# A change to a kernel

A Trainium2 kernel in Tile. Each change is traced through the code before it is run; then its result is given, and at the end why.

## The reference

~~~python
import numpy as np
import jax
import jax.numpy as jnp
def _softmax(x, axis=-1):
    return jax.nn.softmax(x, axis=axis)
def _gelu(x):
    return jax.nn.gelu(x, approximate=True)
def _silu(x):
    return jax.nn.silu(x)
def _sigmoid(x):
    return jax.nn.sigmoid(x)
def _layernorm(x, axis=-1, eps=1e-05):
    m = jnp.mean(x, axis=axis, keepdims=True)
    v = jnp.var(x, axis=axis, keepdims=True)
    return (x - m) / jnp.sqrt(v + eps)
def _scatter_add(tgt, idx, src, axis=0):
    return tgt.at[idx].add(src)
def _segment_sum(src, seg, n):
    return jax.ops.segment_sum(src, seg, n)
kernel_name = 'mk_prb_d1_jaxref_r4_d96c4e'
def setup_inputs(seed: int=0):
    np.random.seed(seed)
    _w = jnp.asarray
    def _L0_attn_setup():
        import jax, jax.numpy as jnp
        import numpy as np
        D_MODEL = 256
        B, S = (4, 1024)
        def _linear_scan(x_scan, a):
            def combine(l, r):
                al, xl = l
                ar, xr = r
                return (al * ar, ar * xl + xr)
            _, h = jax.lax.associative_scan(combine, (a, x_scan), axis=1)
            return h
        key = jax.random.key(seed)
        ks = jax.random.split(key, 4)
        scale = 1.0 / np.sqrt(D_MODEL)
        return {'x': jax.random.normal(ks[0], (B, S, D_MODEL), dtype=jnp.float32), 'Wg': jax.random.normal(ks[1], (D_MODEL, D_MODEL), dtype=jnp.float32) * scale, 'bg': jnp.zeros((D_MODEL,), dtype=jnp.float32), 'Wv': jax.random.normal(ks[2], (D_MODEL, D_MODEL), dtype=jnp.float32) * scale, 'bv': jnp.zeros((D_MODEL,), dtype=jnp.float32), 'Wd': jax.random.normal(ks[3], (D_MODEL, D_MODEL), dtype=jnp.float32) * scale, 'bd': jnp.ones((D_MODEL,), dtype=jnp.float32)}
    _L0_attn_in = _L0_attn_setup()
    def _L0_ffn_setup():
        import jax, jax.numpy as jnp
        import numpy as np
        B, S, D, E, TOP_K = (2, 256, 256, 8, 2)
        H = 4 * D
        key = jax.random.key(seed)
        ks = jax.random.split(key, 12)
        sc = 0.02
        return {'x': jax.random.normal(ks[0], (B, S, D), jnp.float32), 'Wg': jax.random.normal(ks[1], (E, D), jnp.float32) * sc, 'bg': jnp.zeros((E,), jnp.float32), 'bias': jnp.zeros((E,), jnp.float32), 'W1': jax.random.normal(ks[2], (E, H, D), jnp.float32) * sc, 'b1': jnp.zeros((E, H), jnp.float32), 'W2': jax.random.normal(ks[3], (E, D, H), jnp.float32) * sc, 'b2': jnp.zeros((E, D), jnp.float32), 'Ws1': jax.random.normal(ks[4], (H, D), jnp.float32) * sc, 'bs1': jnp.zeros((H,), jnp.float32), 'Ws2': jax.random.normal(ks[5], (D, H), jnp.float32) * sc, 'bs2': jnp.zeros((D,), jnp.float32)}
    _L0_ffn_in = _L0_ffn_setup()
    _d = {'L0_attn_x': _L0_attn_in['x'], 'L0_attn_Wg': _L0_attn_in['Wg'], 'L0_attn_bg': _L0_attn_in['bg'], 'L0_attn_Wv': _L0_attn_in['Wv'], 'L0_attn_bv': _L0_attn_in['bv'], 'L0_attn_Wd': _L0_attn_in['Wd'], 'L0_attn_bd': _L0_attn_in['bd'], 'L0_ffn_Wg': _L0_ffn_in['Wg'], 'L0_ffn_bg': _L0_ffn_in['bg'], 'L0_ffn_bias': _L0_ffn_in['bias'], 'L0_ffn_W1': _L0_ffn_in['W1'], 'L0_ffn_b1': _L0_ffn_in['b1'], 'L0_ffn_W2': _L0_ffn_in['W2'], 'L0_ffn_b2': _L0_ffn_in['b2'], 'L0_ffn_Ws1': _L0_ffn_in['Ws1'], 'L0_ffn_bs1': _L0_ffn_in['bs1'], 'L0_ffn_Ws2': _L0_ffn_in['Ws2'], 'L0_ffn_bs2': _L0_ffn_in['bs2']}
    _x0 = _d['L0_attn_x']
    _d['L0_attn_x'] = jax.random.normal(jax.random.fold_in(jax.random.key(seed), 1), (8, 512, 256), dtype=_x0.dtype)
    del _x0
    return _d
def reference(L0_attn_x, L0_attn_Wg, L0_attn_bg, L0_attn_Wv, L0_attn_bv, L0_attn_Wd, L0_attn_bd, L0_ffn_Wg, L0_ffn_bg, L0_ffn_bias, L0_ffn_W1, L0_ffn_b1, L0_ffn_W2, L0_ffn_b2, L0_ffn_Ws1, L0_ffn_bs1, L0_ffn_Ws2, L0_ffn_bs2):
    def _L0_attn_ref(x, Wg, bg, Wv, bv, Wd, bd):
        import jax, jax.numpy as jnp
        import numpy as np
        D_MODEL = 256
        B, S = (4, 1024)
        def _linear_scan(x_scan, a):
            def combine(l, r):
                al, xl = l
                ar, xr = r
                return (al * ar, ar * xl + xr)
            _, h = jax.lax.associative_scan(combine, (a, x_scan), axis=1)
            return h
        g = jnp.einsum('bsd,de->bse', x, Wg) + bg
        v = jnp.einsum('bsd,de->bse', x, Wv) + bv
        d = jnp.einsum('bsd,de->bse', x, Wd) + bd
        x_scan = jax.nn.sigmoid(g) * jnp.tanh(v)
        a = 0.001 + 0.998 * jax.nn.sigmoid(d)
        return _linear_scan(x_scan, a)
    def _L0_ffn_ref(x, Wg, bg, bias, W1, b1, W2, b2, Ws1, bs1, Ws2, bs2):
        import jax, jax.numpy as jnp
        import numpy as np
        B, S, D, E, TOP_K = (2, 256, 256, 8, 2)
        H = 4 * D
        b, s, d = x.shape
        xf = x.reshape(-1, d)
        T = xf.shape[0]
        scores = jax.nn.sigmoid(xf @ Wg.T + bg + bias)
        top_scores, top_idx = jax.lax.top_k(scores, TOP_K)
        weights = jnp.zeros((T, E), scores.dtype)
        weights = weights.at[jnp.arange(T)[:, None], top_idx].add(top_scores)
        h = jax.nn.gelu(jnp.einsum('td,ehd->teh', xf, W1) + b1, approximate=False)
        eo = jnp.einsum('teh,edh->ted', h, W2) + b2
        combined = jnp.einsum('ted,te->td', eo, weights)
        shared = jax.nn.gelu(xf @ Ws1.T + bs1, approximate=False) @ Ws2.T + bs2
        return (shared + combined).reshape(b, s, d)
    x = L0_attn_x
    xn = _layernorm(x, axis=-1)
    x = x + _L0_attn_ref(xn, L0_attn_Wg, L0_attn_bg, L0_attn_Wv, L0_attn_bv, L0_attn_Wd, L0_attn_bd) + _L0_ffn_ref(xn, L0_ffn_Wg, L0_ffn_bg, L0_ffn_bias, L0_ffn_W1, L0_ffn_b1, L0_ffn_W2, L0_ffn_b2, L0_ffn_Ws1, L0_ffn_bs1, L0_ffn_Ws2, L0_ffn_bs2)
    return x
_drawn_inputs = setup_inputs
def setup_inputs(seed=0):
    import zlib
    import numpy as np
    out = dict(_drawn_inputs(seed))
    spreads = {'L0_attn_bg': (0.0, 0.471),
     'L0_attn_bv': (0.0, 0.1),
     'L0_attn_bd': (1.0, 0.2),
     'L0_ffn_bg': (0.0, 0.1),
     'L0_ffn_bias': (0.0, 0.1),
     'L0_ffn_b1': (0.0, 0.31),
     'L0_ffn_b2': (0.0, 0.1),
     'L0_ffn_bs1': (0.0, 0.268),
     'L0_ffn_bs2': (0.0, 0.1)}
    factors = {}
    for name, (base, spread) in spreads.items():
        noise = np.random.default_rng([zlib.crc32(name.encode()), seed]).standard_normal(out[name].shape)
        drawn = base * np.exp(spread * noise) if base else spread * noise
        out[name] = jnp.asarray(drawn.astype(out[name].dtype))
    for name, factor in factors.items():
        out[name] = (out[name] * factor).astype(out[name].dtype)
    return out
~~~

## The kernel

This version passes the check below.

~~~python
from contextlib import ExitStack
import concourse.bass as bass
import concourse.tile as tile
from concourse import mybir
from concourse.masks import make_identity, make_upper_triangular
from concourse._compat import with_exitstack
F32 = mybir.dt.float32
FR = mybir.dt.float32r
I32 = mybir.dt.int32
AF = mybir.ActivationFunctionType
ALU = mybir.AluOpType
AX = mybir.AxisListType
PSUM = bass.MemoryType.PSUM
DRAM = bass.MemoryType.DRAM
P = 128
D = 256
KD = D // P
B = 8
S = 512
T = B * S
NT = T // P
TB = S // P
E = 8
H = 1024
MH = H // P
ST = 256
SH = ST // P
SHIFT = 8
NJ = 2 * T // ST + E - 1
NS = NJ * ST
NSH = T // ST
WF = 4 * H
EPS = 1e-5
N_BEFORE = 7
class InOrder:
    def __init__(self, tc, engine):
        self.tc, self.engine = tc, engine
    def __getattr__(self, name):
        op = getattr(self.engine, name)
        def call(*args, **kwargs):
            return self.tc.keep_in_program_order(op(*args, **kwargs))
        return call
@with_exitstack
def scan_moe_kernel(ctx, tc, x, wa, ba, wg, gb, wcat, b2, out):
    nc = tc.nc
    pe, dve, act, pool, sp = (
        InOrder(tc, e) for e in (nc.tensor, nc.vector, nc.scalar, nc.gpsimd, nc.sync)
    )
    cst = ctx.enter_context(tc.tile_pool(name="cst", bufs=1))
    s8 = ctx.enter_context(tc.tile_pool(name="s8", bufs=4))
    s4 = ctx.enter_context(tc.tile_pool(name="s4", bufs=13))
    s2 = ctx.enter_context(tc.tile_pool(name="s2", bufs=8))
    s1 = ctx.enter_context(tc.tile_pool(name="s1", bufs=3))
    small = ctx.enter_context(tc.tile_pool(name="small", bufs=4))
    ps_t = ctx.enter_context(tc.tile_pool(name="ps_t", bufs=2, space=PSUM))
    ps_h = ctx.enter_context(tc.tile_pool(name="ps_h", bufs=4, space=PSUM))
    ps_y = ctx.enter_context(tc.tile_pool(name="ps_y", bufs=2, space=PSUM))
    dr = ctx.enter_context(tc.tile_pool(name="dr", bufs=1, space=DRAM))
    def t8(name, tag):
        return s8.tile([P, 2, 1024], FR, tag=tag, name=name)
    def t4(name, dt=F32):
        return s4.tile([P, 1024], dt, tag="s4", name=name)
    def t2(name, dt=F32):
        return s2.tile([P, 512], dt, tag="s2", name=name)
    def tp(name):
        return ps_t.tile([P, 512], F32, tag="tp", name=name)
    def hp(name):
        return ps_h.tile([P, 512], F32, tag="hp", name=name)
    def yp(name):
        return ps_y.tile([P, 512], F32, tag="yp", name=name)
    xnd = dr.tile([T, D], F32, name="xnd")
    tab = dr.tile([P, NS // P], I32, name="tab")
    yg = dr.tile([NS, D], F32, name="yg")
    xts = [dr.tile([P, 2, KD, ST], F32, name=f"xts{t}") for t in range(NSH)]
    def split(hl, raw, n=1024):
        act.copy(hl[:, 0, :n], raw[:, :n])
        dve.tensor_tensor(hl[:, 1, :n], raw[:, :n], hl[:, 0, :n].bitcast(F32), ALU.subtract)
    xacc = cst.tile([P, NT, D], F32, name="xacc")
    xv = x.rearrange("(i p) d -> p i d", p=P)
    def load_x(b):
        sp.dma_start(xacc[:, b * TB : (b + 1) * TB, :], xv[:, b * TB : (b + 1) * TB, :])
    def load_w(name, src, raws):
        for c in range(4):
            raw = t4(f"raw{name}_{c}")
            sp.dma_start(raw, src(c * 1024, (c + 1) * 1024))
            raws[c] = raw
        b1 = small.tile([P, MH], F32, tag="b1", name=f"b1{name}")
        sp.dma_start(b1, src(WF, WF + MH))
        return b1
    def shared_src(a, b):
        return wcat[E, :, a:b]
    load_x(0)
    wgp = cst.tile([P, KD, P], F32, name="wgp")
    pool.memset(wgp, 0.0)
    act.dma_start(wgp[:, :, :E], wg.rearrange("p (k e) -> p k e", k=KD))
    gbr = cst.tile([P, 2, E], F32, name="gbr")
    act.dma_start(gbr, gb.partition_broadcast(P))
    bat = cst.tile([P, 4 * KD], F32, name="bat")
    act.dma_start(bat, ba)
    wa_raw = [t4("wa_raw0"), t4("wa_raw1")]
    for n in range(2):
        sp.dma_start(wa_raw[n][:, :768], wa[:, n * 768 : (n + 1) * 768])
    for b in range(1, B):
        load_x(b)
    epst = cst.tile([P, 1], F32, name="epst")
    pool.memset(epst, EPS)
    ident = cst.tile([P, P], F32, name="ident")
    make_identity(nc, ident)
    tri = cst.tile([P, P], F32, name="tri")
    make_upper_triangular(nc, tri, 1.0, diag=False)
    ones = cst.tile([P, P], F32, name="ones")
    pool.memset(ones, 1.0)
    iot_i = cst.tile([1, NJ], I32, name="iot_i")
    pool.iota(iot_i, pattern=[[1, NJ]], base=0, channel_multiplier=0)
    iot = cst.tile([1, NJ], F32, name="iot")
    pool.tensor_copy(iot, iot_i)
    tok = cst.tile([P, NT], I32, name="tok")
    pool.iota(tok, pattern=[[P, NT]], base=0, channel_multiplier=1)
    tab_s = cst.tile([P, NS // P], I32, name="tab_s")
    pool.memset(tab_s, 0)
    pool.dma_start(tab, tab_s)
    wgx = cst.tile([P, KD, P], FR, name="wgx")
    gbs = cst.tile([P, E], F32, name="gbs")
    mv = cst.tile([P, NT, 2], F32, name="mv")
    sd = cst.tile([P, NT], F32, name="sd")
    rs = cst.tile([P, NT], F32, name="rs")
    xn, xt = {}, {}
    sps = yp("sps").rearrange("p (i w) -> p i w", w=2 * E)
    def stats(b):
        st = small.tile([P, TB, 6], F32, tag="st", name=f"st{b}")
        for i in range(TB):
            dve.bn_stats(st[:, i], xacc[:, b * TB + i, :])
        for i in range(TB):
            dve.bn_aggr(mv[:, b * TB + i], st[:, i])
    def scale(b0, b1):
        i0, i1 = b0 * TB, b1 * TB
        act.activation(sd[:, i0:i1], mv[:, i0:i1, 1], AF.Sqrt, bias=epst)
        dve.reciprocal(rs[:, i0:i1], sd[:, i0:i1])
    def norm(b):
        xb = t4(f"xn{b}")
        for i in range(TB):
            ti = b * TB + i
            dve.tensor_scalar(
                xb[:, i * D : (i + 1) * D], xacc[:, ti, :],
                mv[:, ti, 0:1], rs[:, ti : ti + 1], ALU.subtract, ALU.mult,
            )
        sp.dma_start(
            xnd[b * S : (b + 1) * S, :].rearrange("(i p) d -> p i d", p=P),
            xb.rearrange("p (i d) -> p i d", d=D),
        )
        xn[b] = xb
    def trans(b):
        xb = xn.pop(b)
        xt[b] = t8(f"xt{b}", "hh").rearrange("p h (k t) -> p h k t", k=KD)
        for k in range(KD):
            pt = tp(f"pt{b}_{k}")
            for i in range(TB):
                pe.transpose(
                    pt[:, i * P : (i + 1) * P], xb[:, i * D + k * P : i * D + (k + 1) * P], ident
                )
            act.copy(xt[b][:, 0, k], pt)
            dve.tensor_tensor(xt[b][:, 1, k], pt, xt[b][:, 0, k].bitcast(F32), ALU.subtract)
        for h in range(S // ST):
            sp.dma_start(
                xts[b * (S // ST) + h], xt[b][:, :, :, h * ST : (h + 1) * ST].bitcast(F32)
            )
    lg = {}
    def logits(b):
        lt = hp(f"lt{b}")
        n = 0
        for k in range(KD):
            for a in range(2):
                pe.matmul(lt, wgx[:, k], xt[b][:, a, k], start=n == 0, stop=n == 2 * KD - 1)
                n += 1
        lg[b] = t2(f"lg{b}")
        act.copy(lg[b][: 2 * E], lt[: 2 * E])
    def logits_out(b):
        l = lg.pop(b)
        for i in range(TB):
            pe.transpose(
                sps[:, b * TB + i, :], l[: 2 * E, i * P : (i + 1) * P], ident[: 2 * E, : 2 * E]
            )
    wts = [cst.tile([P, NT], F32, name=f"wt{k}") for k in range(2)]
    posi = [cst.tile([P, NT], I32, name=f"posi{k}") for k in range(2)]
    eidx = cst.tile([1, NJ], I32, name="eidx")
    def ie(v):
        return v.rearrange("p e i -> p i e")
    def over_e(v):
        return v[:, None, :].to_broadcast([P, E, NT])
    def over_i(v):
        return v[:, :, None].to_broadcast([P, E, NT])
    def route_choice():
        ra, rb, rc = t4("ra"), t4("rb"), t4("rc")
        def r(tl, n):
            return tl[:, n * 256 : (n + 1) * 256].rearrange("p (e i) -> p e i", e=E)
        sc, eq, m1h, m2h = (r(ra, n) for n in range(4))
        cc, s2v, mm, cs = (r(rb, n) for n in range(4))
        krank, segm = r(rc, 0), r(rc, 1)
        for e in range(E):
            pool.memset(krank[:, e, :], float(E - e))
        pool.memset(segm, 1.0)
        pool.memset(segm[:, :, 0:1], 0.0)
        dve.tensor_tensor(
            eq, sps[:, :, E:].rearrange("p i e -> p e i"), over_i(gbs), ALU.add
        )
        dve.tensor_tensor(sc, sps[:, :, :E].rearrange("p i e -> p e i"), eq, ALU.add)
        act.activation(sc, sc, AF.Sigmoid)
        for k, (src, hot) in enumerate(((sc, m1h), (s2v, m2h))):
            cm = small.tile([P, NT], F32, tag="cm", name=f"cm{k}")
            dve.tensor_reduce(wts[k], ie(src), AX.X, ALU.max)
            dve.tensor_tensor(eq, src, over_e(wts[k]), ALU.is_equal)
            dve.tensor_tensor(cc, eq, krank, ALU.mult)
            dve.tensor_reduce(cm, ie(cc), AX.X, ALU.max)
            dve.tensor_tensor(hot, cc, over_e(cm), ALU.is_equal)
            if k == 0:
                dve.scalar_tensor_tensor(s2v, hot, -2.0, sc, ALU.mult, ALU.add)
        dve.tensor_tensor(mm, m1h, m2h, ALU.add)
        rsum = small.tile([P, E], F32, tag="rsum", name="rsum", bufs=1)
        dve.tensor_reduce(rsum, mm, AX.X, ALU.add)
        dve.tensor_tensor_scan(
            cs.rearrange("p e i -> p (e i)"), segm.rearrange("p e i -> p (e i)"),
            mm.rearrange("p e i -> p (e i)"), 0.0, ALU.mult, ALU.add,
        )
        return rc, rsum, cs, m1h, m2h, eq, cc
    def route_slots(rc, rsum, cs, m1h, m2h, pf, pr):
        pps = yp("pps")
        pe.matmul(pps[:, :E], ones, rsum, start=True, stop=True)
        pe.matmul(pps[:, E : 2 * E], tri, rsum, start=True, stop=True)
        def sm(name, dt=F32):
            return small.tile([P, E], dt, tag=name, name=name, bufs=1)
        ni, ntl, cum, base = sm("ni", I32), sm("ntl"), sm("cum"), sm("base")
        dve.tensor_scalar(ni, pps[:, :E], float(ST - 1), None, ALU.add)
        dve.tensor_single_scalar(ni, ni, SHIFT, ALU.logical_shift_right)
        dve.tensor_copy(ntl, ni)
        dve.tensor_tensor_scan(cum, ones[:, :E], ntl, 0.0, ALU.mult, ALU.add)
        dve.tensor_tensor(base, cum, ntl, ALU.subtract)
        dve.tensor_scalar(base, base, float(ST), -1.0, ALU.mult, ALU.add)
        dve.tensor_tensor(base, base, pps[:, E : 2 * E], ALU.add)
        dve.tensor_tensor(pf, cs, over_i(base), ALU.add)
        post = [small.tile([P, NT], I32, tag=f"post{k}", name=f"post{k}", bufs=1) for k in range(2)]
        for k, hot in enumerate((m1h, m2h)):
            psf = small.tile([P, NT], F32, tag="cm", name=f"psf{k}")
            row = small.tile([P, NT], I32, tag="cmi", name=f"row{k}", bufs=2)
            dve.tensor_tensor(pr, pf, hot, ALU.mult)
            dve.tensor_reduce(psf, ie(pr), AX.X, ALU.add)
            dve.tensor_copy(posi[k], psf)
            dve.tensor_single_scalar(row, posi[k], P - 1, ALU.bitwise_and)
            dve.tensor_single_scalar(post[k], posi[k], 7, ALU.logical_shift_right)
            dve.scalar_tensor_tensor(post[k], row, float(NS // P), post[k], ALU.mult, ALU.add)
        ec = rc[0:1, 512 : 512 + NJ * E].rearrange("p (j e) -> p j e", e=E)
        dve.tensor_tensor(
            ec, iot[:, :, None].to_broadcast([1, NJ, E]),
            cum[0:1, None, :].to_broadcast([1, NJ, E]), ALU.is_ge,
        )
        ef = small.tile([1, NJ], F32, tag="ef", name="ef", bufs=1)
        dve.tensor_reduce(ef, ec, AX.X, ALU.add)
        dve.tensor_scalar(eidx, ef, float(E - 1), None, ALU.min)
        flat = tab.rearrange("p (c o) -> (p c) o", o=1)
        for ti in range(NT):
            for k in range(2):
                ins = pool.indirect_dma_start(
                    out=flat, out_offset=bass.IndirectOffsetOnAxis(ap=post[k][:, ti : ti + 1], axis=0),
                    in_=tok[:, ti : ti + 1], in_offset=None,
                    bounds_check=NS - 1,
                ).ins
                tc.declare_no_dep(ins, group="scatter", reason="slots are distinct")
                tc.add_to_no_dep_group("scatter", ins)
        pool.dma_start(tab_s, tab)
    war = []
    def wa_hl(w, a, k, et):
        o = (w * KD + k) * D + et * P
        return war[o // 768][:, a, o % 768 : o % 768 + P]
    acts, hs = {}, {}
    def scan_mm(b, et):
        got = []
        for w, fn in enumerate((AF.Sigmoid, AF.Tanh, AF.Sigmoid)):
            ph = hp(f"pa{b}_{et}_{w}")
            n = 0
            for k in range(KD):
                for a, wl in ((0, 0), (1, 0), (0, 1)):
                    pe.matmul(
                        ph, wa_hl(w, wl, k, et), xt[b][:, a, k], start=n == 0, stop=n == 3 * KD - 1
                    )
                    n += 1
            sa = t2(f"sa{b}_{et}_{w}")
            act.activation(sa, ph, fn, bias=bat[:, w * KD + et : w * KD + et + 1])
            got.append(sa)
        acts[b, et] = got
    def scan_run(b, et):
        g, v, d = acts.pop((b, et))
        dve.tensor_scalar(d, d, 0.998, 0.001, ALU.mult, ALU.add)
        dve.tensor_tensor(g, g, v, ALU.mult)
        dve.tensor_tensor_scan(v, d, g, 0.0, ALU.mult, ALU.add)
        hs[b, et] = v
    def scan_bias(b, et):
        v = hs[b, et]
        act.activation(v, v, AF.Identity, bias=bat[:, 3 * KD + et : 3 * KD + et + 1])
    def scan_out(b):
        for et in range(KD):
            v = hs.pop((b, et))
            pt = tp(f"ph{b}_{et}")
            for i in range(TB):
                pe.transpose(pt[:, i * P : (i + 1) * P], v[:, i * P : (i + 1) * P], ident)
            xs = xacc[:, b * TB : (b + 1) * TB, et * P : (et + 1) * P]
            dve.tensor_tensor(xs, pt.rearrange("p (i e) -> p i e", e=P), xs, ALU.add)
    def layer1(name, half, w, b1, xt):
        hf = t4(f"hf{name}_{half}")
        wv = w[half].rearrange("p h (c k f) -> p h c k f", c=2, k=KD)
        for c in range(2):
            ph = hp(f"ph{name}_{half}_{c}")
            for q in range(2):
                n = 0
                for k in range(KD):
                    for a, wl in ((0, 0), (1, 0), (0, 1)):
                        pe.matmul(
                            ph[:, q * ST : (q + 1) * ST],
                            wv[:, wl, c, k, q * P : (q + 1) * P],
                            xt[:, a, k],
                            start=n == 0, stop=n == 3 * KD - 1,
                        )
                        n += 1
            for q in range(2):
                m = half * 4 + c * 2 + q
                act.activation(
                    hf[:, (c * 2 + q) * ST : (c * 2 + q + 1) * ST],
                    ph[:, q * ST : (q + 1) * ST], AF.Gelu, bias=b1[:, m : m + 1],
                )
        return hf
    def split_h(name, half, hf):
        hh = t8(f"hh{name}_{half}", "hh")
        if half == 0:
            act.copy(hh[:, 0], hf)
        else:
            dve.tensor_copy(hh[:, 0], hf)
        dve.tensor_tensor(hh[:, 1], hf, hh[:, 0].bitcast(F32), ALU.subtract)
        return hh
    def layer2(name, w, hl):
        py = yp(f"py{name}")
        for s in range(SH):
            n = 0
            for m in range(MH):
                wv = w[2 + m // 4].rearrange("p h (m d) -> p h m d", m=4)[:, :, m % 4]
                hv = hl[m // 4].rearrange("p h (m t) -> p h m t", m=4)[:, :, m % 4]
                for a, wl in ((0, 0), (0, 1), (1, 0)):
                    pe.matmul(
                        py[:, s * D : (s + 1) * D],
                        hv[:, a, s * P : (s + 1) * P], wv[:, wl],
                        start=n == 0, stop=n == 3 * MH - 1,
                    )
                    n += 1
        return py
    parts = [0] * NSH
    def part_done(t):
        parts[t] += 1
        if parts[t] == 2:
            sp.dma_start(
                out[t * ST : (t + 1) * ST, :].rearrange("(s p) d -> p s d", p=P),
                xacc[:, t * SH : (t + 1) * SH, :],
            )
    def gather(t):
        yt = t4(f"yt{t}").rearrange("p (s k d) -> p s k d", s=SH, k=2)
        for s in range(SH):
            ti = t * SH + s
            for k in range(2):
                pool.indirect_dma_start(
                    out=yt[:, s, k, :], out_offset=None, in_=yg,
                    in_offset=bass.IndirectOffsetOnAxis(ap=posi[k][:, ti : ti + 1], axis=0),
                    bounds_check=NS - 1,
                )
        return t, yt
    def combine(t, yt):
        for s in range(SH):
            ti = t * SH + s
            for k in range(2):
                dve.scalar_tensor_tensor(
                    xacc[:, ti], yt[:, s, k], wts[k][:, ti : ti + 1], xacc[:, ti], ALU.mult, ALU.add
                )
        part_done(t)
    class Shared:
        def __init__(self, t, first):
            self.t, self.name, self.head = t, f"s{t}", first or self
            self.w, self.raws = {}, {}
        def load(self):
            if self.head is self:
                self.b1 = load_w(self.name, shared_src, self.raws)
        def load_bias(self):
            pass
        def load_rows(self):
            rows = t4(f"xs{self.t}", FR)
            sp.dma_start(rows.bitcast(F32), xts[self.t].rearrange("p h k t -> p (h k t)"))
            self.xt = rows.rearrange("p (h k t) -> p h k t", h=2, k=KD)
        def split(self, c):
            if self.head is self:
                self.w[c] = t8(f"w{self.name}_{c}", "w1" if c < 2 else "w2")
                split(self.w[c], self.raws.pop(c))
        def prepare(self):
            pass
        def first(self, half):
            if half == 0:
                self.hf, self.hl = [], []
            self.hf.append(layer1(self.name, half, self.head.w, self.head.b1, self.xt))
        def split_h(self, half):
            self.hl.append(split_h(self.name, half, self.hf[half]))
        def second(self):
            py = layer2(self.name, self.head.w, self.hl)
            xs = xacc[:, self.t * SH : (self.t + 1) * SH, :]
            dve.tensor_tensor(xs, py.rearrange("p (s d) -> p s d", s=SH), xs, ALU.add)
            part_done(self.t)
    class Routed(Shared):
        def __init__(self, j):
            self.t, self.name, self.head = j, f"e{j}", self
            self.w, self.raws = {}, {}
        def load(self):
            ev = nc.sync.value_load(eidx[0:1, self.t : self.t + 1], min_val=0, max_val=E - 1)
            self.b1 = load_w(
                self.name,
                lambda a, b: wcat[bass.ds(ev, 1), :, a:b].rearrange("o p f -> p (o f)"),
                self.raws,
            )
            self.ev = ev
        def load_bias(self):
            self.bb = s1.tile([P, D], F32, tag="bb", name=f"bb{self.t}")
            sp.dma_start(
                self.bb, b2[bass.ds(self.ev, 1), :].rearrange("o d -> (o d)").partition_broadcast(P)
            )
        def load_rows(self):
            self.rows = s2.tile([P, SH, D], F32, tag="s2", name=f"xr{self.t}")
            for s in range(SH):
                c = self.t * SH + s
                pool.indirect_dma_start(
                    out=self.rows[:, s, :], out_offset=None, in_=xnd,
                    in_offset=bass.IndirectOffsetOnAxis(ap=tab_s[:, c : c + 1], axis=0),
                    bounds_check=T - 1,
                )
        def prepare(self):
            pt = tp(f"px{self.t}").rearrange("p (k t) -> p k t", k=KD)
            for k in range(KD):
                for s in range(SH):
                    pe.transpose(
                        pt[:, k, s * P : (s + 1) * P], self.rows[:, s, k * P : (k + 1) * P], ident
                    )
            self.xt = t4(f"xe{self.t}", FR).rearrange("p (h k t) -> p h k t", h=2, k=KD)
            act.copy(self.xt[:, 0], pt)
            dve.tensor_tensor(self.xt[:, 1], pt, self.xt[:, 0].bitcast(F32), ALU.subtract)
        def second(self):
            py = layer2(self.name, self.w, self.hl)
            ys = s2.tile([P, SH, D], F32, tag="s2", name=f"ys{self.t}")
            dve.tensor_tensor(
                ys, py.rearrange("p (s d) -> p s d", s=SH),
                self.bb[:, None, :].to_broadcast([P, SH, D]), ALU.add,
            )
            pool.dma_start(
                yg[self.t * ST : (self.t + 1) * ST, :].rearrange("(s p) d -> p s d", p=P), ys
            )
    jobs = []
    for t in range(N_BEFORE):
        jobs.append(Shared(t, jobs[0] if t else None))
    jobs += [Routed(j) for j in range(NJ)]
    again = N_BEFORE + NJ
    for t in range(N_BEFORE, NSH):
        jobs.append(Shared(t, jobs[again] if t > N_BEFORE else None))
    act.activation(sd[:, :1], epst, AF.Sqrt, bias=epst)
    act.copy(wgx, wgp)
    pool.tensor_tensor(wgx[:, :, E : 2 * E], wgp[:, :, :E], wgx[:, :, :E].bitcast(F32), ALU.subtract)
    stats(0)
    scale(0, 1)
    for n in range(2):
        war.append(t8(f"war{n}", "w1"))
        act.copy(war[n][:, 0, :768], wa_raw[n][:, :768])
        pool.tensor_tensor(
            war[n][:, 1, :768], wa_raw[n][:, :768], war[n][:, 0, :768].bitcast(F32), ALU.subtract
        )
    norm(0)
    trans(0)
    logits(0)
    stats(1)
    scale(1, 2)
    norm(1)
    jobs[0].load()
    ahead = [(1,), (2,), (3,), (4, 5), (6, 7), (), (), (), ()]
    stat = [(2, 3), (4, 5), (6, 7), (), (), (), (), ()]
    for b in range(B):
        new = ahead[b]
        scan_mm(b, 0)
        if b == 0:
            logits_out(0)
        for n in new[:1]:
            trans(n)
        for n in new[1:]:
            norm(n)
        scan_run(b, 0)
        scan_mm(b, 1)
        scan_bias(b, 0)
        for n in new[1:]:
            trans(n)
        for n in new:
            logits(n)
        for n in stat[b]:
            stats(n)
        if b == 0:
            scale(2, 4)
        if b == 2:
            scale(4, B)
        for n in ahead[b + 1][:1]:
            norm(n)
        scan_run(b, 1)
        scan_bias(b, 1)
        if b > 0:
            scan_out(b - 1)
        for n in new:
            logits_out(n)
        if b == 2:
            dve.tensor_tensor(gbs, gbr[:, 0], gbr[:, 1], ALU.add)
        if b == 3:
            jobs[0].split(0)
            jobs[0].load_rows()
            jobs[1].load_rows()
        if b == 4:
            chosen = route_choice()
        if b == 5:
            route_slots(*chosen)
            jobs[0].split(1)
        if b == 6:
            jobs[0].split(2)
        if b == 7:
            jobs[0].split(3)
    todo, got = list(range(NSH)), []
    for n, job in enumerate(jobs):
        nxt = jobs[n + 1] if n + 1 < len(jobs) else None
        if n + 2 < len(jobs):
            jobs[n + 2].load()
            jobs[n + 2].load_rows()
        if nxt:
            nxt.load_bias()
            nxt.split(0)
        job.first(0)
        job.split_h(0)
        if nxt:
            nxt.split(1)
        job.first(1)
        if nxt:
            nxt.prepare()
        job.split_h(1)
        if n == 0:
            scan_out(B - 1)
        else:
            jobs[n - 1].second()
        if nxt:
            nxt.split(2)
            nxt.split(3)
        if n >= again:
            for t, yt in got:
                combine(t, yt)
            got = [gather(t) for t in todo[:2]]
            del todo[:2]
    jobs[-1].second()
def kernel(**inputs):
    import numpy as np
    import concourse.bacc as bacc
    from concourse.bass_utils import run_bass_kernel_spmd as run
    a = {k: np.asarray(v) for k, v in inputs.items()}
    def kt(w):
        return w.reshape(KD, P, -1).transpose(1, 0, 2)
    arrays = {}
    arrays["x"] = a["L0_attn_x"].reshape(T, D)
    arrays["wa"] = np.concatenate(
        [kt(a[f"L0_attn_{n}"]).reshape(P, -1) for n in ("Wg", "Wv", "Wd")], axis=1
    )
    arrays["ba"] = np.concatenate(
        [a[f"L0_attn_{n}"].reshape(KD, P).T for n in ("bg", "bv", "bd")]
        + [a["L0_ffn_bs2"].reshape(KD, P).T],
        axis=1,
    )
    arrays["wg"] = kt(a["L0_ffn_Wg"].T).reshape(P, -1)
    arrays["gb"] = np.stack([a["L0_ffn_bg"], a["L0_ffn_bias"]])
    w1 = np.concatenate([a["L0_ffn_W1"], a["L0_ffn_Ws1"][None]])
    w2 = np.concatenate([a["L0_ffn_W2"], a["L0_ffn_Ws2"][None]])
    b1 = np.concatenate([a["L0_ffn_b1"], a["L0_ffn_bs1"][None]])
    w1 = w1.reshape(E + 1, 4, H // 4, KD, P).transpose(0, 4, 1, 3, 2).reshape(E + 1, P, -1)
    w2 = w2.reshape(E + 1, D, MH, P).transpose(0, 3, 2, 1).reshape(E + 1, P, -1)
    b1 = b1.reshape(E + 1, MH, P).transpose(0, 2, 1)
    arrays["wcat"] = np.concatenate([w1, w2, b1], axis=2)
    arrays["b2"] = a["L0_ffn_b2"]
    arrays = {f"in_{k}": np.ascontiguousarray(v) for k, v in arrays.items()}
    nc = bacc.Bacc("TRN2", target_bir_lowering=False, num_devices=1)
    args = [
        nc.dram_tensor(k, v.shape, mybir.dt.from_np(v.dtype), kind="ExternalInput").ap()
        for k, v in arrays.items()
    ]
    o = nc.dram_tensor("out_0", (T, D), F32, kind="ExternalOutput").ap()
    with tile.TileContext(nc, schedule_with_timeline_sim=True) as tc:
        scan_moe_kernel(tc, *args, o)
    r = run(nc, [arrays], core_ids=[0])
    return r.results[0]["out_0"].reshape(B, S, D)
~~~

## The check

Each version is built for the chip and then run in the instruction-level simulator with its race detector on. The run must end, and the outputs must be finite and agree with the reference within bounds. A version can fail by a data race, a semaphore race, a deadlock, NaN or inf, wrong values, a read of memory that it has not written, or a refusal by the build. The simulator fills memory that was never written with NaN and refuses most reads of bytes that still belong to an earlier tile. Tile gives a tile its slot at its first write; tiles of one tag take their slots in the order in which the code first writes them, while other ready work may be reordered; a deadlock over slots is found when the kernel is built. The race detector takes semaphore waits and drains, with what follows from them, as order. Queue order serves between TensorE's matmuls and transposes, except in the row-tile case below; on another engine it does not order a compute instruction's write after an earlier compute instruction's read, whatever the distance. It also counts as data races, when nothing orders them, two engines on one PSUM bank and 32-partition quadrant, reads included; two matmuls from different row tiles of one tiling mode into one bank and quadrant; and two Pool instructions in which different Q7 cores both read or both write the same 16 partitions, the cores being counted from each operand's start partition. A wait on an engine's compute instruction covers its earlier compute instructions. Most reads of SBUF or PSUM bytes last written under another tensor's name are refused, padding included.

## Change 1, to the kernel above

~~~diff
--- before.py
+++ after.py
@@ -31,7 +31,7 @@
 NSH = T // ST
 WF = 4 * H
 EPS = 1e-5
-N_BEFORE = 7
+N_BEFORE = 8
 class InOrder:
     def __init__(self, tc, engine):
         self.tc, self.engine = tc, engine
@@ -477,53 +477,41 @@
     scale(1, 2)
     norm(1)
     jobs[0].load()
-    ahead = [(1,), (2,), (3,), (4, 5), (6, 7), (), (), (), ()]
     stat = [(2, 3), (4, 5), (6, 7), (), (), (), (), ()]
     for b in range(B):
-        new = ahead[b]
+        n = b + 1
         scan_mm(b, 0)
-        if b == 0:
-            logits_out(0)
-        for n in new[:1]:
+        logits_out(b)
+        if b > 0:
+            scan_bias(b - 1, 1)
+        if n < B:
             trans(n)
-        for n in new[1:]:
-            norm(n)
         scan_run(b, 0)
+        if b == B - 1:
+            chosen = route_choice()
         scan_mm(b, 1)
         scan_bias(b, 0)
-        for n in new[1:]:
-            trans(n)
-        for n in new:
+        if n < B:
             logits(n)
-        for n in stat[b]:
-            stats(n)
+        for m in stat[b]:
+            stats(m)
         if b == 0:
             scale(2, 4)
         if b == 2:
             scale(4, B)
-        for n in ahead[b + 1][:1]:
-            norm(n)
+        if n + 1 < B:
+            norm(n + 1)
         scan_run(b, 1)
-        scan_bias(b, 1)
         if b > 0:
             scan_out(b - 1)
-        for n in new:
-            logits_out(n)
         if b == 2:
             dve.tensor_tensor(gbs, gbr[:, 0], gbr[:, 1], ALU.add)
-        if b == 3:
-            jobs[0].split(0)
+        if 3 <= b < B - 1:
+            jobs[0].split(b - 3)
+        if b == 5:
             jobs[0].load_rows()
             jobs[1].load_rows()
-        if b == 4:
-            chosen = route_choice()
-        if b == 5:
-            route_slots(*chosen)
-            jobs[0].split(1)
-        if b == 6:
-            jobs[0].split(2)
-        if b == 7:
-            jobs[0].split(3)
+    scan_bias(B - 1, 1)
     todo, got = list(range(NSH)), []
     for n, job in enumerate(jobs):
         nxt = jobs[n + 1] if n + 1 < len(jobs) else None
@@ -537,6 +525,8 @@
         job.split_h(0)
         if nxt:
             nxt.split(1)
+        if n == 0:
+            route_slots(*chosen)
         job.first(1)
         if nxt:
             nxt.prepare()
~~~

### Trace

**Step 1. The hunks in order.**
- `N_BEFORE` goes from 7 to 8. It sets the length of the first run of `Shared` jobs, the value of `again`, the head of the second run, and the range `range(N_BEFORE, NSH)`.
- The `ahead` table goes. Each trip now does `trans(b+1)`, `logits(b+1)` and `norm(b+2)`. This touches tags `hh`, `s4`, `s2`, `hp`, `tp`.
- `logits_out(b)` moves to the top of trip b and writes the PSUM tile `sps`.
- `scan_bias(b, 1)` moves to the top of trip b+1, with one last call after the loop.
- `route_choice()` moves to b = 7 (tiles `ra`, `rb`, `rc` of tag `s4`).
- `jobs[0].split(c)` moves to b = 3..6, and the two `load_rows()` calls move to b = 5.
- `route_slots(*chosen)` moves into the job loop at n = 0. It writes `posi`, `eidx`, `tab`, `tab_s` and takes `pps` of tag `yp`.

**Step 2. Is every batch normalised and transposed before its use?** Before the loop: `norm(0)`, `trans(0)`, `logits(0)`, `norm(1)`. Trip 0 does `trans(1)`, `logits(1)`, `stats(2)`, `stats(3)`, `scale(2, 4)`, `norm(2)`. Trip 2 does `trans(3)`, `stats(6)`, `stats(7)`, `scale(4, B)`, `norm(4)`; `stats(4)` and `stats(5)` were issued in trip 1. Trip 5 does `trans(6)` and `norm(7)`. Trip 6 does `trans(7)`, and `n + 1 < B` is 8 < 8, so there is no norm. Trip 7 has n = 8 and does neither. All eight are produced once, and `xn.pop(b)` always finds its key.

**Step 3. The scan bias.** `hs[b, 1]` is set by `scan_run(b, 1)` in trip b. Trip b+1 calls `scan_bias(b, 1)`, and `scan_out(b)` pops it at the end of that trip. For b = 7 the bias follows the loop, and `scan_out(B - 1)` comes at n = 0. Each of the 16 tiles is biased once, before its transpose.

**Step 4. Slots of tag `s2`, eight of them.** At `scan_mm(b, 0)` the live tiles are `hs(b-1,0)`, `hs(b-1,1)`, `lg[b]` and three new `sa`: six. After `scan_run(b, 0)` two `sa` are free and `lg[b]` has been read. `scan_mm(b, 1)` then gives 2 + 1 + 3 = 6, and `lg[b+1]` makes 7. `scan_out(b-1)` frees two before the next trip. Nothing here has to wait for a later instruction.

**Step 5. Tags `hh`, `w1`, `w2`, four slots each.** In `hh`, `xt[b]` and `xt[b+1]` are live, fewer than before. In `w1`, `war0` and `war1` plus `jobs[0].w[0]` (b = 3) and `w[1]` (b = 4) make four exactly. The next `w1` tile is written by `jobs[8].split(0)` at n = 7, after `scan_mm(7, 1)` has finished with `war`. In `w2` two are used by then.

**Step 6. Tag `s4`, 13 slots.** The four raws of job 0 are consumed by b = 6. At n = 0 the live tiles are `xs0`, `xs1`, `xs2`, `ra`, `rb`, `rc` and `hf`: seven. `route_slots` takes no new `s4` tile, so holding the three route tiles across half a job does not exhaust the tag.

**Step 7. Does `route_choice` read a full `sps`?** `logits_out(7)` stands at the top of trip 7 and fills columns 28..31. `route_choice()` follows later in that trip. Its DVE reads depend on those transposes through the tile, and PE does not write `sps` again. `gbs` is written at b = 2. Both `yp` slots are then `sps` and `pps`; the first `py` comes at n = 1, when the reads of `sps` are issued.

**Step 8. Routing results before their readers.** `route_slots` runs at n = 0. The first routed job is `jobs[8]`, whose `load()` is called at n = 6: `value_load(eidx...)` and `tab_s[:, c : c + 1]` come after their writers. `jobs[0]` and `jobs[1]` read `xts[0]` and `xts[1]`, stored by `trans(0)` before the loop. The largest early index, `xts[7]`, belongs to batch 3 and was stored in trip 2.

**Step 9. The job list.** NJ = 2·4096/256 + 7 = 39 and NSH = 16. Jobs 0..7 are shared t = 0..7, jobs 8..46 are routed, and again = 47. Jobs 47..54 are t = 8..15. `jobs[again] if t > N_BEFORE else None` gives job 47 as the head for t = 9..15. Indices hold.

**Step 10. Do eight trips finish the combine pipeline?** The code is `if n >= again:` combine all of `got`, then `got = [gather(t) for t in todo[:2]]`. It has one trip of delay.
- n = 47: `got` is empty, gather 0 and 1.
- n = 48: combine 0, 1; gather 2, 3.
- n = 51: combine 6, 7; gather 8, 9.
- n = 54, the last: combine 12, 13; gather 14, 15.

The loop then ends, and only `jobs[-1].second()` follows. No `combine` is issued for t = 14 and t = 15. With `N_BEFORE = 7` there were nine trips, 46..54, and the ninth combined 14 and 15. Eight gather trips plus one drain trip need nine, and the change leaves eight.

**Step 11. What follows for the output.** `part_done(t)` issues the store to `out` only when `parts[t] == 2`. For t = 14 the shared `second()` at n = 54 brings it to 1; for t = 15 the final `second()` does the same. Neither reaches 2. Rows 3584..4095 of `out` are stored by no instruction, since this DMA is the only writer of `out`. They are not merely lacking the expert term: they are never written. Memory never written holds NaN in the simulator, and no on-chip instruction reads those rows; they are met when the output is examined.

**Step 12. Remaining race places.** The moved `route_slots` keeps its `scatter` group and its tracked `pool.dma_start(tab_s, tab)`. `pps` has its own bank. The unused `yt` tiles of t = 14, 15 are written and never read.

**Step 13. Weighing.** Slots, order and routing hold up. The certain fault, on every schedule, is the lost last combine: two 256-row blocks of `out` are unwritten. The forecast is non-finite output. Should the output buffer start as zeros, the same fault would show as wrong values instead, which is less likely given the NaN fill.

Verdict before the run: it produces NaN or inf (chance of passing: 2 in 100).

### Result

The version produced NaN or inf.

~~~text
output 0 (8, 512, 256): relative error nan (under 2e-2 is asked for); farthest at (7, 0, 0): nan for -1.0364383459091187; 131072 of 1048576 elements are not finite
~~~

## Trying a fix

Step 10 found this fault, and step 11 its effect: 131072 non-finite elements are 512 rows of 256, the blocks t = 14 and 15, starting at (7, 0, 0). The repair must combine the last `got` after `jobs[-1].second()`, keeping `N_BEFORE = 8`.

~~~diff
--- before.py
+++ after.py
@@ -545,4 +545,6 @@
             del todo[:2]
     jobs[-1].second()
+    for t, yt in got:
+        combine(t, yt)
 def kernel(**inputs):
     import numpy as np
~~~

After the loop `got` holds t = 14 and 15, and the shared half of both has been issued, so each `combine` raises `parts` to 2 and issues its store. The patch takes no new tile: both `yt` tiles already exist and now gain a reader. Tile tracks those reads and the updates of `xacc`. The remaining risk is a wrong value elsewhere that the nan relative error hid; the order traced for routing and scan makes that unlikely. Chance of passing: 95 in 100.

The patched version passed the check.

The run confirms that the added loop supplies the missing stores and that the outputs agree within bounds; the patched version was not run on a chip. The patch cures the fault and keeps all of change 1. Only `jobs[-1].second()` now stands between the last `gather` calls and their `combine`, where the kernel before change 1 had a whole trip. The try's "must combine the last `got` after `jobs[-1].second()`" is too strict: `parts[t]` counts both halves in either order, so a combine before that call would also serve. Putting `N_BEFORE` back to 7 would also restore the ninth trip (not run), but it would take back that line of the change.

## Why change 1 failed

The deciding rule is the code's own count of trips: a loop that combines the previous `got` before it gathers two blocks needs one trip more than it has pairs of blocks, or a drain after it. That unstored rows are met as NaN comes from the check's terms. The kernel before the change had the same loop and no drain, protected by its ninth trip, 46..54.

A chip would be harmed too: no instruction stores those rows, so they hold whatever the buffer held (not run).

The trace in hindsight. Steps 10 and 11 decided it, by running the delayed `got` pipeline to its last trip and following `parts[t]` to the store. Recounted: NJ = 39, again = 47, 55 jobs, eight trips, rows 3584..4095. The slot counts of `s2` (six, then seven) and the four `w1` tiles hold as well. The first result settles the doubt left in step 13 about a zeroed output buffer: the rows came back nan. It also shows that the build and the run reached the comparison, so the reordered transposes, biases and late `route_slots` stopped neither. The relative error was nan there and said nothing of the accuracy of the other elements; the patched version, which keeps that reordering, passed and so answers for it.

To carry over. When a change alters a constant that sets how many trips a one-trip-delayed gather and combine loop makes, count the trips against the groups gathered per trip plus one draining trip, or look for a drain after the loop, and check that every output block reaches its store condition.
